# A change to a kernel

A Trainium2 kernel in raw Bass. Each change is traced through the code before it is run; then its result is given, and at the end why.

## The inputs

From the reference program:

~~~python
kernel_name = 'mk_recurrent_d2_jaxref_r4_5d888d'
~~~

The reference program's inputs, by name, type and shape:

~~~text
L0_attn_x: float32 [4, 2048, 256]
L0_attn_A_log: float32 [256, 16]
L0_attn_W_delta: float32 [256, 256]
L0_attn_b_delta: float32 [256]
L0_attn_W_B: float32 [256, 16]
L0_attn_W_C: float32 [256, 16]
L0_attn_D_skip: float32 [256]
L0_attn_norm_weight: float32 [256]
L0_ffn_Ws1: float32 [256, 128]
L0_ffn_Ws2: float32 [128, 256]
L0_ffn_W1: float32 [8, 256, 128]
L0_ffn_W2: float32 [8, 128, 256]
L0_ffn_Wr: float32 [256, 8]
L1_attn_Wq: float32 [256, 256]
L1_attn_bq: float32 [256]
L1_attn_Wk: float32 [256, 256]
L1_attn_bk: float32 [256]
L1_attn_Wv: float32 [256, 256]
L1_attn_bv: float32 [256]
L1_attn_Wp: float32 [256, 256]
L1_attn_bp: float32 [256]
L1_attn_lambda_q1: float32 [8, 1, 16]
L1_attn_lambda_k1: float32 [8, 1, 16]
L1_attn_lambda_q2: float32 [8, 1, 16]
L1_attn_lambda_k2: float32 [8, 1, 16]
L1_ffn_Wg: float32 [8, 256]
L1_ffn_W1: float32 [8, 256, 1024]
L1_ffn_W2: float32 [8, 512, 256]
~~~

## The kernel

This version passes the check below. Parts that the changes do not touch are left out, as marked.

~~~python
import numpy as np
import concourse.bass as bass
from concourse import mybir
from contextlib import ExitStack
from collections import namedtuple
F32 = mybir.dt.float32
BF16 = mybir.dt.bfloat16
I32 = mybir.dt.int32
U32 = mybir.dt.uint32
ALU = mybir.AluOpType
ACT = mybir.ActivationFunctionType
AX_X = mybir.AxisListType.X
P = 128
B, L, D = 4, 2048, 256
NS = 16
T = B * L
KD = D // P
TILES = L // P
HALF = L // 2
BANK = 512
# ... lines 21 to 26 left out
def stage_sems(nc, ctx, stage, names):
    found = {n: ctx.enter_context(nc.semaphore(f"{stage}_{n}")) for n in names.split()}
    def clear():
        nums = sorted(x.num for x in found.values())
        first = nums[0]
        for n, after in zip(nums, nums[1:] + [None]):
            if after != n + 1:
                nc.sync.sem_clear(range(first, n + 1))
                first = after
        nc.all_engine_barrier()
    return named(clear=clear, **found)
def prepare_batch(nc, b, io, m):
    with ExitStack() as ctx:
        s = stage_sems(nc, ctx, "prepare_batch", "x_in0 x_in1 x_in2 x_in3 zeroed stats mv root rstd ms root2 rr x0 xr turned evac_a evac_d z zb t_abs t_exp t_ln sp th delta lnd sq u bc bcx p1 r1 p2 r2")
        x0, xr = m.nat, m.work[:, 0:4096].rearrange("p (i d) -> p i d", i=TILES)
        t1 = m.work[:, 4096:8192].rearrange("p (k t) -> p k t", k=KD)
        bcx, r1 = m.work[0:96, 8192:10240], m.work[0:96, 10240:12288]
        p2 = m.work[0:96, 12288:13312].bitcast(BF16)
        stats, mv, sm = m.stats, m.mv, m.small
        x_in = (s.x_in0, s.x_in1, s.x_in2, s.x_in3)
        with nc.Block() as block:
            @block.sync
            def _(sp):
                for g in range(4):
                    sp.dma_start(m.x[:, bass.ts(g, 4), :], io.x[bass.ts(b, 1), bass.ts(g, BANK), :].rearrange("o (i p) d -> p (o i) d", p=P)).then_inc(x_in[g], 16)
# ... lines 52 to 56 left out
            def _(dve):
# ... lines 58 to 66 left out
                dve.tensor_tensor(sm[:, 2, :], sm[:, 1, :], sm[:, 1, :], ALU.mult).then_inc(s.ms, 1)
                dve.wait_ge(s.ms, 1)
                dve.wait_ge(s.mv, TILES)
                dve.tensor_tensor(sm[:, 3, :], sm[:, 2, :], mv[:, :, 1], ALU.mult).then_inc(s.ms, 1)
                for i in range(TILES + 2):
                    if i < TILES:
                        dve.tensor_scalar(x0[:, i, :], m.x[:, i, :], mv[:, i, 0:1], sm[:, 1, i:i + 1],
                                          ALU.subtract, ALU.mult).then_inc(s.x0, 1)
# ... lines 75 to 77 left out
                    if i >= 2:
                        dve.wait_ge(s.rr, 1)
                        dve.wait_ge(s.x0, i - 1)
                        dve.tensor_scalar(xr[:, i - 2, :], x0[:, i - 2, :], sm[:, 5, i - 2:i - 1], None, ALU.mult).then_inc(s.xr, 1)
                for g in range(4):
                    for k in range(KD):
                        dve.wait_ge(s.turned, g * KD + k + 1)
                        dve.tensor_scalar(m.xrT[:, k, bass.ts(g, BANK)], m.bank[g * KD + k][:, :], m.nw[:, k:k + 1],
                                          None, ALU.mult).then_inc(s.evac_d, 1)
                for k in range(KD):
                    dve.wait_ge(s.zb, 4 * (k + 1))
                    dve.scalar_tensor_tensor(t1[:, k, :], m.lnd[:, k, :], -1.0, m.lnd[:, k, :], ALU.mult, ALU.max).then_inc(s.t_abs, 1)
                for k in range(KD):
                    dve.wait_ge(s.t_ln, k + 1)
                    dve.scalar_tensor_tensor(m.lnd[:, k, :], m.lnd[:, k, :], 0.0, t1[:, k, :], ALU.max, ALU.add).then_inc(s.sp, 1)
                dve.wait_ge(s.p1, 1)
                dve.tensor_tensor(r1, bcx, m.bc3[:], ALU.subtract).then_inc(s.r1, 1)
                for k in range(KD):
                    dve.wait_ge(s.th, k + 1)
                    dve.tensor_scalar(m.lnd[:, k, :], m.lnd[:, k, :], HALFSPAN, CENTER, ALU.mult, ALU.add).then_inc(s.delta, 1)
# ... lines 98 to 100 left out
                dve.tensor_copy(m.bc3[32:64, :], r1[32:64, :]).then_inc(s.r2, 1)
                dve.wait_ge(s.r2, 2)
                dve.tensor_copy(m.bc3[64:96, :], bcx[64:96, :]).then_inc(s.r2, 1)
                for k in range(KD):
                    dve.wait_ge(s.sq, k + 1)
                    dve.tensor_tensor(m.u[:, k, :], t1[:, k, :], m.xrT[:, k, :], ALU.mult).then_inc(s.u, 1)
            @block.scalar
            def _(act):
                act.wait_ge(s.mv, TILES)
                act.activation(sm[:, 0, :], mv[:, :, 1], ACT.Sqrt, bias=m.eps[:, 0:1]).then_inc(s.root, 1)
                act.wait_ge(s.ms, 2)
                act.activation(sm[:, 4, :], sm[:, 3, :], ACT.Sqrt, bias=m.eps[:, 1:2]).then_inc(s.root2, 1)
                for j in range(8):
                    k, g = j // 4, j % 4
                    act.wait_ge(s.z, j + 1)
                    act.activation(m.lnd[:, k, bass.ts(g, BANK)], m.bank[j][:, :], ACT.Identity,
                                   bias=m.bd[:, k:k + 1]).then_inc(s.zb, 1)
                    if j == 5:
                        act.wait_ge(s.t_abs, 1)
                        act.activation(t1[:, 0, :], t1[:, 0, :], ACT.Exp, scale=-1.0).then_inc(s.t_exp, 1)
                act.wait_ge(s.t_exp, 1)
                act.activation(t1[:, 0, :], t1[:, 0, :], ACT.Ln, bias=1.0).then_inc(s.t_ln, 1)
                act.wait_ge(s.t_abs, 2)
                act.activation(t1[:, 1, :], t1[:, 1, :], ACT.Exp, scale=-1.0).then_inc(s.t_exp, 1)
                act.wait_ge(s.t_exp, 2)
                act.activation(t1[:, 1, :], t1[:, 1, :], ACT.Ln, bias=1.0).then_inc(s.t_ln, 1)
                for g in range(4):
                    act.wait_ge(s.bc, g + 1)
                    act.copy(bcx[:, bass.ts(g, BANK)], m.bank[g][0:96, :]).then_inc(s.bcx, 1)
                act.wait_ge(s.bcx, 4)
                act.copy(m.bc3[:], bcx).then_inc(s.p1, 1)
                for k in range(KD):
                    act.wait_ge(s.sp, k + 1)
                    act.activation(m.lnd[:, k, :], m.lnd[:, k, :], ACT.Tanh, scale=1.0 / HALFSPAN, bias=m.eps[:, 2:3]).then_inc(s.th, 1)
                act.wait_ge(s.r1, 1)
                act.copy(p2, r1).then_inc(s.p2, 1)
                for k in range(KD):
                    act.wait_ge(s.delta, k + 1)
                    act.activation(m.lnd[:, k, :], m.lnd[:, k, :], ACT.Ln).then_inc(s.lnd, 1)
                for k in range(KD):
                    act.wait_ge(s.lnd, k + 1)
                    act.activation(t1[:, k, :], m.lnd[:, k, :], ACT.Exp, scale=0.5).then_inc(s.sq, 1)
                for n in range(8):
                    g, k = n // KD, n % KD
                    act.wait_ge(s.turned, 8 + n + 1)
                    act.copy(m.x0T[:, k, bass.ts(g, BANK)], m.bank[4 + n % 4][:, :]).then_inc(s.evac_a, 1)
            @block.tensor
            def _(pe):
                for g in range(4):
                    pe.wait_ge(s.xr, 4 * g + 4)
                    for k in range(KD):
                        for q in range(4):
                            t = pe.transpose(m.bank[g * KD + k][:, bass.ts(q, P)], xr[:, 4 * g + q, bass.ts(k, P)], m.ident[:])
                        t.then_inc(s.turned, 1)
                for j in range(8):
                    k, g = j // 4, j % 4
                    pe.wait_ge(s.evac_d, max(KD * (g + 1), j + 1))
                    for c in range(KD):
                        mm = pe.matmul(m.bank[j][:, :], m.wd[:, c, bass.ts(k, P)], m.xrT[:, c, bass.ts(g, BANK)],
                                       start=(c == 0), stop=(c == KD - 1))
                    mm.then_inc(s.z, 1)
                for g in range(4):
                    pe.wait_ge(s.zb, g + 1)
                    for c in range(KD):
                        mm = pe.matmul(m.bank[g][0:96, :], m.wbc[:, c, :], m.xrT[:, c, bass.ts(g, BANK)],
                                       start=(c == 0), stop=(c == KD - 1))
                    mm.then_inc(s.bc, 1)
                for n in range(8):
                    g, k = n // KD, n % KD
                    pe.wait_ge(s.x0, 4 * g + 4)
                    if n < 4:
                        pe.wait_ge(s.zb, 4 + n + 1)
                    else:
                        pe.wait_ge(s.evac_a, n - 3)
                    for q in range(4):
# ... lines 176 to 307 stand in the diff
        s = stage_sems(nc, ctx, "routed", "hid relu sq out acc")
        relu = [m.work[:, bass.ts(n, BANK)] for n in range(4)]
        sq = [m.work[:, bass.ts(n, BANK)] for n in range(4, 8)]
        with nc.Block() as block:
            @block.tensor
            def _(pe):
                for g in range(4):
                    for c in range(KD):
                        mm = pe.matmul(m.bank[g][:, :], m.w1[:, c, :], m.x0T[:, c, bass.ts(g, BANK)],
                                       start=(c == 0), stop=(c == KD - 1))
                    mm.then_inc(s.hid, 1)
                for i in range(TILES):
                    pe.wait_ge(s.sq, i // 4 + 1)
                    if i >= 4:
                        pe.wait_ge(s.acc, i - 3)
                    pe.matmul(m.bank[4 + i % 4][:, 0:D], sq[i // 4][:, bass.ts(i % 4, P)], m.w2[:],
                              start=True, stop=True).then_inc(s.out, 1)
            @block.scalar
            def _(act):
                for g in range(4):
                    act.wait_ge(s.hid, g + 1)
                    act.activation(relu[g], m.bank[g][:, :], ACT.Relu).then_inc(s.relu, 1)
                    act.wait_ge(s.relu, g + 1)
                    act.activation(sq[g], relu[g], ACT.Square).then_inc(s.sq, 1)
            @block.vector
            def _(dve):
                for i in range(TILES):
                    dve.wait_ge(s.out, i + 1)
                    dve.scalar_tensor_tensor(m.nat[:, i, :], m.bank[4 + i % 4][:, 0:D], m.prob[:, i, bass.ds(e, 1)],
                                             m.nat[:, i, :], ALU.mult, ALU.add).then_inc(s.acc, 1)
        s.clear()
def shared_expert(nc, m):
    with ExitStack() as ctx:
        s = stage_sems(nc, ctx, "shared", "logit top diff ex s1 s2 prob pmax count flag hid relu sq out acc")
        lg, top, t = m.lg, m.top, m.small
        relu = [m.work[:, bass.ts(n, BANK)] for n in range(4)]
        sq = [m.work[:, bass.ts(n, BANK)] for n in range(4, 8)]
        with nc.Block() as block:
            @block.tensor
            def _(pe):
                for i in range(TILES):
                    for c in range(KD):
                        mm = pe.matmul(m.bank[2][:, bass.ts(i, E0)], m.x0T[:, c, bass.ts(i, P)], m.wr[:, c, :],
                                       start=(c == 0), stop=(c == KD - 1))
                mm.then_inc(s.logit, 1)
                for g in range(4):
                    if g >= 2:
                        pe.wait_ge(s.relu, g - 1)
                    for c in range(KD):
                        mm = pe.matmul(m.bank[g % 2], m.ws1[:, c, :], m.x0T[:, c, bass.ts(g, BANK)],
                                       start=(c == 0), stop=(c == KD - 1))
                    mm.then_inc(s.hid, 1)
# ... lines 360 to 368 left out
            def _(dve):
# ... lines 370 to 377 left out
                dve.tensor_scalar(t[:, 2, :], t[:, 1, :], 1.0, None, ALU.add).then_inc(s.s1, 1)
                dve.wait_ge(s.s1, 1)
                dve.tensor_scalar(t[:, 3, :], t[:, 2, :], 1.0, None, ALU.is_equal).then_inc(s.s2, 1)
                for i in range(TILES):
                    dve.wait_ge(s.s2, 1)
                    dve.tensor_scalar(m.prob[:, i, :], lg[:, i, :], top[:, i, 0:1], t[:, 3, i:i + 1],
                                      ALU.is_equal, ALU.mult).then_inc(s.prob, 1)
# ... lines 385 to 401 left out
def load_expert(nc, w1, w2, m):
    with ExitStack() as ctx:
        s = stage_sems(nc, ctx, "load_expert", "w_in")
# ... lines 405 to 411 left out
def finish_batch(nc, b, io, m):
    with ExitStack() as ctx:
        s = stage_sems(nc, ctx, "finish_batch", "turned sig silu g x1 stats mv root rstd xn turned2 evac stored")
        sig = m.work[:, 0:4096].rearrange("p (i d) -> p i d", i=TILES)
        xn = m.work[:, 4096:8192].rearrange("p (i d) -> p i d", i=TILES)
        stats, mv, sm = m.stats, m.mv, m.small
        with nc.Block() as block:
            @block.scalar
            def _(act):
                for g in range(4):
                    act.activation(sig[:, bass.ts(g, 4), :], m.nat[:, bass.ts(g, 4), :], ACT.Sigmoid).then_inc(s.sig, 1)
                def evac(g):
                    for k in range(KD):
                        act.wait_ge(s.turned2, g * KD + k + 1)
                        act.copy(m.x0T[:, k, bass.ts(g, BANK)], m.bank[g * KD + k][:, :]).then_inc(s.evac, 1)
                for g in range(4):
                    act.wait_ge(s.mv, 4 * (g + 1))
                    act.activation(sm[:, 0, bass.ts(g, 4)], mv[:, bass.ts(g, 4), 1], ACT.Sqrt, bias=m.eps[:, 0:1]).then_inc(s.root, 1)
# ... lines 430 to 434 left out
            def _(pool):
                for g in range(4):
                    four = bass.ts(g, 4)
                    pool.wait_ge(s.sig, g + 1)
                    pool.tensor_tensor(sig[:, four, :], sig[:, four, :], m.nat[:, four, :], ALU.mult).then_inc(s.silu, 1)
            @block.tensor
            def _(pe):
                for i in range(TILES):
                    if i >= 8:
                        pe.wait_ge(s.g, i - 7)
                    for k in range(KD):
                        t = pe.transpose(m.bank[i % 8][:, bass.ts(k, P)], m.sT[:, k, bass.ts(i, P)], m.ident[:])
                    t.then_inc(s.turned, 1)
                for g in range(4):
                    pe.wait_ge(s.xn, 4 * g + 4)
                    for k in range(KD):
                        pe.wait_ge(s.g, 8 + g * KD + k + 1)
                        for q in range(4):
                            t = pe.transpose(m.bank[g * KD + k][:, bass.ts(q, P)], xn[:, 4 * g + q, bass.ts(k, P)], m.ident[:])
                        t.then_inc(s.turned2, 1)
            @block.vector
            def _(dve):
                def sums(g):
                    dve.wait_ge(s.silu, g + 1)
                    for i in range(4 * g, 4 * g + 4):
                        dve.wait_ge(s.turned, i + 1)
                        dve.tensor_tensor(sig[:, i, :], sig[:, i, :], m.bank[i % 8][:, 0:D], ALU.mult).then_inc(s.g, 1)
                    for i in range(4 * g, 4 * g + 4):
                        dve.wait_ge(s.g, i + 1)
                        dve.tensor_tensor(m.x[:, i, :], m.x[:, i, :], sig[:, i, :], ALU.add).then_inc(s.x1, 1)
# ... lines 465 to 470 left out
                def norm(g):
# ... lines 472 to 474 left out
                    for i in range(4 * g, 4 * g + 4):
                        dve.wait_ge(s.mv, i + 1)
                        dve.tensor_scalar(xn[:, i, :], m.x[:, i, :], mv[:, i, 0:1], sm[:, 1, i:i + 1],
                                          ALU.subtract, ALU.mult).then_inc(s.xn, 1)
# ... lines 479 to 484 left out
            def _(sp):
# ... lines 486 to 493 left out
                for g in range(2):
                    sp.wait_ge(s.evac, 4 * (g + 1))
                    for k in range(KD):
                        sp.dma_start(io.xnT[bass.ts(b, 1), k, :, bass.ts(g, 2 * BANK)].rearrange("o p t -> p (o t)"),
                                     m.x0T[:, k, bass.ts(g, 2 * BANK)]).then_inc(s.stored, 16)
                sp.wait_ge(s.stored, 16 * 8)
        s.clear()
def build_first_layer(nc, io):
    with ExitStack() as ctx:
        t = {}
        def sb(name, shape, dt=F32):
            made = ctx.enter_context(nc.sbuf_tensor("l0_" + name, shape, dt))
# ... lines 506 to 509 left out
        sb("xrT", [P, KD, L])
        sb("lnd", [P, KD, L])
        sb("u", [P, KD, L])
        sb("sT", [P, KD, L])
        sb("work", [P, 16 * HALF])
        sb("bc3", [96, L], BF16)
        sb("sel", [96, 2 * NS * P], BF16)
        sb("ident", [P, P])
        sb("dskip", [P, KD, P])
# ... lines 519 to 524 left out
        sb("nw", [P, KD]); sb("bd", [P, KD]); sb("ds", [P, KD])
        sb("alog", [P, KD, NS]); sb("ainv", [P, KD, NS]); sb("adec", [P, KD, NS])
        sb("carry", [P, KD, NS])
# ... lines 528 to 531 left out
        s = stage_sems(nc, ctx, "build_first_layer", "w_in const_ready")
        with ExitStack() as c2:
            with nc.Block() as block:
                @block.sync
                def _(sp):
                    cols = [(m.wd, io.W_delta.rearrange("(c p) n -> p c n", p=P)), (m.wr, io.Wr.rearrange("(c p) n -> p c n", p=P)),
                            (m.alog, io.A_log.rearrange("(c p) n -> p c n", p=P)), (m.ident, io.ident), (m.sel, io.sel),
                            (m.ws1, io.Ws1.rearrange("(c p) f -> p c f", p=P)), (m.ws2, io.Ws2)]
                    for r in range(3):
                        cols.append((m.wbc[:, :, 32 * r:32 * r + NS], io.W_B.rearrange("(c p) n -> p c n", p=P)))
                        cols.append((m.wbc[:, :, 32 * r + NS:32 * r + 32], io.W_C.rearrange("(c p) n -> p c n", p=P)))
                    with nc.allow_non_contiguous_dma(reason="three columns of 128 numbers"):
                        for t, v in ((m.nw, io.norm_weight), (m.bd, io.b_delta), (m.ds, io.D_skip)):
                            sp.dma_start(t, v.rearrange("(c p) -> p c", p=P)).then_inc(s.w_in, 16)
                        for t, v in cols:
                            sp.dma_start(t, v).then_inc(s.w_in, 16)
                    sp.wait_ge(s.w_in, 16 * (3 + len(cols)))
                @block.vector
                def _(dve):
                    dve.memset(m.ones, 1.0)
                    dve.memset(m.zero, 0.0)
                    dve.memset(m.eps[:, 0:1], LN_EPS)
                    dve.memset(m.eps[:, 1:2], RMS_EPS)
                    dve.memset(m.eps[:, 2:3], -CENTER / HALFSPAN)
                    dve.wait_ge(s.w_in, 16 * 16)
                    for k in range(KD):
                        dve.tensor_scalar(m.dskip[:, k, :], m.ident[:], m.ds[:, k:k + 1], None, ALU.mult)
                    dve.tensor_scalar(m.ainv[:], m.alog[:], -1.0, LN2, ALU.mult, ALU.add)
                    dve.tensor_scalar(m.adec[:], m.alog[:], -0.5, LN2 / 2, ALU.mult, ALU.add)
        s.clear()
        ps = ctx.enter_context(nc.psum_tensor("l0_ps", [P, 8, BANK], F32))
        t["bank"] = [ps[:, i, :] for i in range(8)]
        t["pair"] = [ps[:, 2 * i:2 * i + 2, :] for i in range(4)]
# ... lines 565 to 572 stand in the diff
                with nc.Fori(0, E0) as e:
                    load_expert(nc, io.W1[bass.ts(e, 1), :, :].rearrange("o d f -> (o d) f"),
                                io.W2[bass.ts(e, 1), :, :].rearrange("o f d -> (o f) d"), m)
                    routed_expert(nc, e, m)
            finish_batch(nc, b, io, m)
E1, I1 = 8, 512
CAP = int(T * 2 * 1.25 / E1)
SLOTS = E1 * CAP
ROWS = 512
BLOCKS = CAP // ROWS
FAR = float(1 << 20)
def route_batch(nc, b, j, io, m):
    with ExitStack() as ctx:
        s = stage_sems(nc, ctx, f"route{j}", "xt_in x_in logit lg top idx chain counts base_ok gates kept")
        lg, top, idx, fidx = m.lg, m.top, m.idx, m.fidx
        oh, pos, base, tmp = m.oh, m.pos, m.base, m.tmp
        with nc.Block() as block:
            @block.sync
            def _(sp):
                for k in range(KD):
                    sp.dma_start(m.xT[:, k, :], io.xnT[bass.ts(b, 1), k, :, :].rearrange("o p t -> p (o t)")).then_inc(s.xt_in, 16)
                sp.dma_start(m.xn[:, j, :, :], io.xn[bass.ts(b, 1), :, :].rearrange("o (i p) d -> p (o i) d", p=P)).then_inc(s.x_in, 16)
                sp.wait_ge(s.x_in, 16)
                sp.wait_ge(s.gates, 4)
                sp.dma_start(io.places[bass.ts(b, 1), :, :, :].rearrange("o p k i -> (o p) k i"), m.gidx).then_inc(s.kept, 16)
# ... lines 598 to 600 left out
            def _(pe):
                pe.wait_ge(s.xt_in, 32)
                for i in range(TILES):
                    for c in range(KD):
                        mm = pe.matmul(m.bank[0][:, bass.ts(i, E1)], m.xT[:, c, bass.ts(i, P)], m.wg[:, c, :],
                                       start=(c == 0), stop=(c == KD - 1))
                mm.then_inc(s.logit, 1)
# ... lines 608 to 611 left out
            def _(dve):
# ... lines 613 to 632 left out
                then(dve.tensor_tensor(oh[:, 2, :, :], oh[:, 0, :, :], oh[:, 1, :, :], ALU.add))
# ... lines 634 to 636 left out
                for e in range(E1):
                    dve.tensor_tensor_scan(base[:, e, 1:TILES + 1], m.ones[:, 0:TILES], m.count[:, e, :], base[:, e, 0:1],
                                           ALU.mult, ALU.add).then_inc(s.chain, 1)
                n[0] += E1
                dve.wait_ge(s.chain, n[0])
                then(dve.tensor_tensor(pos, base[:, :, 0:TILES].rearrange("p e i -> p i e"),
                                       m.bank[1][:, 0:TILES * E1].rearrange("p (i e) -> p i e", e=E1), ALU.add))
                for k in range(2):
                    place, keep, slot, near = (tmp[:, 4 * k + q, :] for q in range(4))
                    then(dve.tensor_tensor(oh[:, k, :, :], oh[:, k, :, :], pos, ALU.mult))
                    then(dve.tensor_reduce(place, oh[:, k, :, :], AX_X, ALU.add))
                    then(dve.tensor_scalar(keep, place, float(CAP), None, ALU.is_lt))
                    then(dve.scalar_tensor_tensor(slot, fidx[:, k, :], float(CAP), place, ALU.mult, ALU.add))
                    then(dve.scalar_tensor_tensor(slot, keep, -FAR, slot, ALU.mult, ALU.add))
                    then(dve.tensor_scalar(m.sidx[:, j, k, :], slot, FAR, None, ALU.add))
                    then(dve.tensor_scalar(near, place, float(CAP - 1), None, ALU.min))
                    then(dve.scalar_tensor_tensor(near, fidx[:, k, :], float(CAP), near, ALU.mult, ALU.add))
# ... lines 654 to 658 left out
                    dve.tensor_tensor(m.gate[:, k, :], m.gate[:, k, :], keep, ALU.mult).then_inc(s.gates, 1)
            @block.scalar
            def _(act):
                for k in range(2):
                    act.wait_ge(s.base_ok, k + 1)
                    act.activation(m.gate[:, k, :], m.diff[:, k, :], ACT.Sigmoid).then_inc(s.gates, 1)
# ... lines 665 to 674 left out
def run_experts(nc, io, m):
    with ExitStack() as ctx:
        s = stage_sems(nc, ctx, "exp", "w0 w1 x0 x1 turned xt hid gelu prod out y st0 st1 wfree")
        wl, xl, st = (s.w0, s.w1), (s.x0, s.x1), (s.st0, s.st1)
        TURN, HID = [m.bank[0], m.bank[1]], [m.pair[1], m.pair[2]]
        Y = m.pair[3]
        T0, X0, H0, G0, O0, Y0, S0 = 4, 2, 8, 2, 4, 2, 16
        PER = 2 * BLOCKS
        with nc.Block() as block:
            @block.sync
            def _(sp):
                def weights(e, buf):
                    sp.dma_start(m.w1[:, buf, :, :], io.eW1[bass.ds(e, 1), :, :].rearrange("o (c p) f -> p (o c) f", p=P)).then_inc(wl[buf], 16)
                    sp.dma_start(m.w2[:, buf, :, :], io.eW2[bass.ds(e, 1), :, :].rearrange("o (c p) d -> p (o c) d", p=P)).then_inc(wl[buf], 16)
                def rows_out(n, c):
                    sp.wait_ge(s.y, 2 * n + 2 + Y0)
                    sp.dma_start(io.yd[bass.ds(n * ROWS, ROWS), :].rearrange("(i p) d -> p i d", p=P), m.yout[:, c % 2, :, :]).then_inc(st[c % 2], 16)
# ... lines 692 to 694 left out
                with sp.Fori(0, E1 // 2) as g:
                    for e in range(2):
                        sp.wait_ge(s.wfree, 2 * g + e + 1)
                        weights((2 * g + e + 1) % E1, 1 - e)
                        for c in range(e * BLOCKS, (e + 1) * BLOCKS):
# ... lines 700 to 702 left out
                            sp.dma_start(m.xin[:, (c + 1) % 2, :, :], io.xd[bass.ds(nxt * ROWS, ROWS), :].rearrange("(i p) d -> p i d", p=P)).then_inc(xl[(c + 1) % 2], 16)
# ... lines 704 to 709 left out
            def _(pe):
# ... lines 711 to 714 left out
                def turn(n, c, loads):
                    pe.wait_ge(xl[c % 2], loads)
                    pe.wait_ge(s.xt, 2 * n - 2 + 2 + X0)
                    for k in range(KD):
                        for q in range(4):
                            t = pe.transpose(TURN[k][:, bass.ts(q, P)], m.xin[:, c % 2, q, bass.ts(k, P)], m.ident)
                        t.then_inc(s.turned, 1)
                def hidden(n, c, e, mt):
                    pe.wait_ge(s.prod, 4 * n + mt - 1 + G0)
                    for half in range(2):
                        for k in range(KD):
                            col = half * I1 + mt * P
                            mm = pe.matmul(HID[mt % 2][:, half, :], m.w1[:, e, k, col:col + P], m.xt[:, c % 2, k, :],
                                           start=(k == 0), stop=(k == KD - 1))
                    mm.then_inc(s.hid, 1)
                def outputs(n, c, e):
                    for k in range(4):
                        pe.wait_ge(s.prod, 4 * n + k + 1 + G0)
                        for r in range(4):
                            if k == 0 and r % 2 == 0:
                                pe.wait_ge(s.y, 2 * n + r // 2 - 1 + Y0)
                            mm = pe.matmul(Y[:, r // 2, (r % 2) * D:(r % 2 + 1) * D], m.ht[:, c % 2, k, bass.ts(r, P)], m.w2[:, e, k, :],
                                           start=(k == 0 and r % 2 == 0), stop=(k == 3), skip_group_check=True)
                            if k == 3 and r % 2:
                                mm.then_inc(s.out, 1)
# ... lines 740 to 756 left out
            def _(act):
                act.sem_inc(s.xt, X0)
                def evac(n, c):
                    act.wait_ge(s.hid, 4 * n - 4 + H0)
                    for k in range(KD):
                        act.wait_ge(s.turned, 2 * n + k + 1 + T0)
                        act.copy(m.xt[:, c % 2, k, :], TURN[k]).then_inc(s.xt, 1)
                act.wait_ge(s.hid, H0)
                for k in range(KD):
                    act.wait_ge(s.turned, k + 1 + T0)
                    act.copy(m.xt[:, 0, k, :], TURN[k]).then_inc(s.xt, 1)
# ... lines 768 to 776 left out
            def _(dve):
# ... lines 778 to 781 left out
                with dve.Fori(0, E1 // 2) as g:
                    for c in range(PER):
                        n = PER * g + c
                        dve.wait_ge(s.out, 2 * n - 2 + O0)
                        for mt in range(4):
                            dve.wait_ge(s.gelu, 4 * n + mt + 1)
                            dve.tensor_tensor(m.ht[:, c % 2, mt, :], m.g[:, mt % 2, :], HID[mt % 2][:, 1, :], ALU.mult).then_inc(s.prod, 1)
# ... lines 789 to 793 left out
def build_second_ffn(nc, io):
    with ExitStack() as ctx:
# ... lines 796 to 801 left out
        sb("ident", [P, P])
        sb("gidx", [P, 2, TILES], U32); sb("gate", [P, 2, TILES])
        m = named(**t)
        with ExitStack() as c2:
# ... lines 806 to 813 left out
            s = stage_sems(nc, c2, "ff_load", "w_in")
# ... lines 815 to 848 left out
STACK = 6 * HD
# ... lines 850 to 853 left out
def project_batch(nc, b, io, m):
    with ExitStack() as ctx:
        s = stage_sems(nc, ctx, "project", "x0 x1 x2 x3 proj out p1 r1 p2 p3 v v_out stored")
        full, r1, parts = m.full, m.r1, (m.p1, m.p2, m.p3)
        UNITS = 2 * KD
        x_in = (s.x0, s.x1, s.x2, s.x3)
        with nc.Block() as block:
            @block.sync
            def _(sp):
                for g in range(4):
                    for k in range(KD):
                        sp.dma_start(m.xT[:, k, bass.ts(g, BANK)], io.xnT[bass.ts(b, 1), k, :, bass.ts(g, BANK)].rearrange("o p t -> p (o t)")).then_inc(x_in[g], 16)
# ... lines 866 to 879 left out
                sp.wait_ge(s.stored, 16 * (1 + 3 * UNITS))
            @block.tensor
            def _(pe):
                for i in range(TILES):
# ... lines 884 to 887 left out
                    for c in range(KD):
                        mm = pe.matmul(m.bank[i % 8][:, 0:D], m.xT[:, c, bass.ts(i, P)], m.wv[:, c, :],
                                       start=(c == 0), stop=(c == KD - 1))
                    mm.then_inc(s.v, 1)
                for u in range(UNITS):
                    w, k = u // KD, u % KD
                    for g in range(4):
# ... lines 895 to 899 left out
                        for c in range(KD):
                            mm = pe.matmul(m.bank[n % 8], (m.wq, m.wk)[w][:, c, bass.ts(k, P)], m.xT[:, c, bass.ts(g, BANK)],
                                           start=(c == 0), stop=(c == KD - 1))
                        mm.then_inc(s.proj, 1)
            @block.scalar
            def _(act):
                for u in range(UNITS + 1):
                    if u < UNITS:
                        w, k = u // KD, u % KD
                        for g in range(4):
                            n = 4 * u + g
                            act.wait_ge(s.proj, n + 1)
                            act.activation(full[:, u, bass.ts(g, BANK)], m.bank[n % 8], ACT.Identity, bias=(m.bq, m.bk)[w][:, k:k + 1]).then_inc(s.out, 1)
                        act.wait_ge(s.out, 4 * (u + 1))
                        act.copy(m.p1[:, u, :], full[:, u, :]).then_inc(s.p1, 1)
                    if u:
                        act.wait_ge(s.r1, u)
                        act.copy(m.p2[:, u - 1, :], r1[:, u - 1, :]).then_inc(s.p2, 1)
            @block.vector
            def _(dve):
                for i in range(TILES):
                    dve.wait_ge(s.v, i + 1)
                    dve.tensor_tensor(m.v[:, :, i, 0:HD], m.bank[i % 8][:, 0:D].rearrange("p (h d) -> p h d", d=HD),
                                      m.bv.rearrange("p (h d) -> p h d", d=HD), ALU.add).then_inc(s.v_out, 1)
# ... lines 924 to 932 left out
def combine_experts(pool, io, m):
# ... lines 934 to 937 left out
    with pool.Fori(0, B) as b:
# ... lines 939 to 941 left out
        pool.tensor_tensor(m.gate, m.gate_in, m.units, ALU.mult).then_inc(m.gate_ready, 1)
        for part in range(PARTS):
# ... lines 944 to 952 left out
            pool.tensor_tensor(m.y, m.y, gates, ALU.mult).then_inc(m.gated, 1)
            pool.wait_ge(m.gated, done + 1)
            pool.tensor_tensor(m.fsum, m.y[:, 0, :, :], m.y[:, 1, :, :], ALU.add).then_inc(m.summed, 1)
# ... lines 956 to 959 left out
def attend(nc, io, m):
    with ExitStack() as ctx:
        s = stage_sems(nc, ctx, "att", "init loaded v_loaded score ex av o_copy o2 ring ring_free mpart mfin mneg mhi mlo mrow rec a_out")
# ... lines 963 to 966 left out
        ROUND, QUARTER, LAG = 4, 256, 6
        with nc.Block() as block:
            @block.sync
            def _(sp):
                def load(h, buf):
                    src_q, src_k = io.qp.rearrange("b h n d t -> (b h) n d t"), io.kp.rearrange("b h n d t -> (b h) n d t")
                    row = 0
                    for (q0, nq), (k0, nk) in zip(PARTS_Q, PARTS_K):
                        sp.dma_start(m.qs[row:row + HD * nq, buf, :],
                                     src_q[bass.ds(h, 1), q0:q0 + nq, :, :].rearrange("o n d t -> (o n d) t")).then_inc(s.loaded, 16)
                        for r in range(nq):
                            sp.dma_start(m.ks[row + HD * r:row + HD * (r + 1), buf, :],
                                         src_k[bass.ds(h, 1), k0, :, :].rearrange("o d t -> (o d) t")).then_inc(s.loaded, 16)
                        row += HD * nq
                def load_v(h, buf):
                    sp.dma_start(m.vst[:, buf, :, :], io.vp.rearrange("b h p t -> (b h) p t")[bass.ds(h, 1), :, :].rearrange("o p (i c) -> p (o i) c", c=32)).then_inc(s.v_loaded, 16)
                def rows(step, half, buf):
                    sp.wait_ge(s.mlo, step + 1)
# ... lines 985 to 1018 left out
            def _(pe):
# ... lines 1020 to 1023 left out
                def turn(n, wait, mf):
                    pe.wait_ge(s.mfin, mf)
                    pe.wait_ge(s.ring_free, wait)
                    pe.transpose(ring[n % 2][0:8, 0:P], m.mx[:], m.ident[:]).then_inc(s.ring, 1)
                def values(r, quarter, par):
                    cols = slice(QUARTER * (quarter % 2), QUARTER * (quarter % 2 + 1))
                    for q in range(ROUND):
                        kt = ROUND * r + q
                        mm = pe.matmul(O[32 * q:32 * q + 32, quarter // 2, cols], m.vst[:, par, kt, :], m.E[:, kt, bass.ts(quarter, QUARTER)],
                                       start=(r == 0 and quarter % 2 == 0), stop=(r == 3), skip_group_check=True)
                    if quarter % 2:
                        mm.then_inc(s.av, 1)
                def normalise(t, n, wait, t1):
                    pe.wait_ge(s.o_copy, t1)
                    pe.wait_ge(s.ring_free, wait)
                    for i in range(8):
                        mm = pe.matmul(ring[n % 2][:, 17 * i:17 * i + 17], m.osb[:, bass.ts(i, P)], m.selsum[:], start=True, stop=True)
                    mm.then_inc(s.ring, 1)
# ... lines 1042 to 1058 left out
                def step(h, t, j, half):
                    local = 0
                    nxt = (j + 1) % 4
                    def w():
                        return PRO + NRING * t + local + 1
                    pe.wait_ge(s.mrow, 32 * (t + 1))
                    if half == 0:
                        pe.wait_ge(s.loaded, LOAD * (h + 2))
                        pe.wait_ge(s.v_loaded, 16 * (h + 1))
                    for kt in range(KT):
                        pe.wait_ge(s.ex, 16 * t + kt - 2 + 1 + EX0)
                        for hf in range(2):
                            mm = pe.matmul(S[kt % 2][:, hf, :], m.ks[0:STACK + 2, j, bass.ts(kt, P)],
                                           m.qs[0:STACK + 2, j, half * QB + hf * BANK:half * QB + (hf + 1) * BANK],
                                           start=True, stop=True)
                        mm.then_inc(s.score, 1)
                        peak(8 * half + kt // 2, 2 * kt % 4, nxt, PRO + local, w())
                        local += 1
                        if kt == 3:
                            turn(PRO + local, w(), t + 2)
                            local += 1
                        if kt == 9:
                            normalise(t, PRO + local, w(), 2 * t + 2)
                            local += 1
                        r, quarter = (kt - LAG) // ROUND % ROUND, (kt - LAG) % ROUND
                        if quarter == 0:
                            pe.wait_ge(s.ex, 16 * t + ROUND * ((kt - LAG) // ROUND + 1) + EX0)
                        if r == 0 and quarter % 2 == 0:
                            pe.wait_ge(s.o_copy, 2 * t + quarter // 2 + 1)
                        values(r, quarter, (j if half or kt >= LAG else j + 1) % 2)
                        peak(8 * half + kt // 2, 2 * kt % 4 + 1, nxt, PRO + local, w())
                        local += 1
                    assert local == NRING
# ... lines 1092 to 1101 left out
            def _(act):
                act.sem_inc(s.ex, EX0)
                def copy_out(t, bank):
                    act.wait_ge(s.av, 8 * t + 2 + bank + AV0)
                    act.wait_ge(s.o2, t + 1)
                    act.copy(m.osb[:, bass.ts(bank, BANK)], O[:, bank, :]).then_inc(s.o_copy, 1)
                def step(t):
                    for kt in range(KT):
                        act.wait_ge(s.score, 16 * t + kt + 1)
                        if kt % ROUND == 0:
                            act.wait_ge(s.av, 8 * t + 2 * (kt // ROUND) - 3 + AV0)
                        act.activation(m.E[:, kt, :], S[kt % 2].rearrange("p a b -> p (a b)"), ACT.Exp, scale=SCALE).then_inc(s.ex, 1)
                        if kt in (3, 5):
                            copy_out(t, kt // 2 - 1)
# ... lines 1116 to 1121 left out
            def _(dve):
# ... lines 1123 to 1128 left out
                def last(t, ready):
                    dve.wait_ge(s.ring_free, ready + RF0)
                    dve.tensor_reduce(m.mx[:], m.mpart[:].rearrange("p (i c) -> p i c", c=4), AX_X, ALU.max).then_inc(s.mfin, 1)
                def turn(t, n, ready, rows_out):
# ... lines 1133 to 1135 left out
                    dve.tensor_scalar(m.mneg[:], ring[n % 2][0:8, 0:P], -1.0, None, ALU.mult).then_inc(s.ring_free, 1)
# ... lines 1137 to 1163 left out
                def step(h, t, half):
                    local = 0
                    dve.wait_ge(s.mfin, t + 2)
                    for job in range(32):
                        peak(job, PRO + local, PRO + NRING * t + local + 1)
                        local += 1
                        if job == 6:
                            turn(t + 1, PRO + local, PRO + NRING * t + local + 1, 32 * (t + 1))
                            local += 1
                        if job == 18:
                            normalise(h + half, 1 - half, t, PRO + local, PRO + NRING * t + local + 1)
                            local += 1
                    last(t, PRO + NRING * t + local)
# ... lines 1177 to 1182 left out
def output_batch(nc, b, io, m):
    with ExitStack() as ctx:
        s = stage_sems(nc, ctx, "output", "f_in x_in mix turned evac out s_out sig silu prod sum stored")
        PARTS = TILES // FT
        with nc.Block() as block:
            @block.vector
            def _(dve):
                for g in range(PARTS):
                    for k in range(KD):
                        src = m.A[:, bass.ds(b * H1 + 1 + 8 * k, 8), :, :]
                        for i in range(FT * g, FT * (g + 1)):
                            dst = m.mix[:, i, bass.ts(k, P)].rearrange("p (h d) -> p h d", d=HD)
# ... lines 1195 to 1220 left out
            def _(pe):
# ... lines 1222 to 1227 left out
                for i in range(TILES):
# ... lines 1229 to 1231 left out
                    for c in range(KD):
                        mm = pe.matmul(m.bank[i % 8][:, 0:D], m.outT[:, c, bass.ts(i, P)], m.wp[:, c, :],
# ... lines 1234 to 1263 left out
        sb("ident", [P, P])
# ... lines 1265 to 1356 left out
def kernel(**inputs):
# ... lines 1358 to 1381 left out
    sel = np.zeros((3, 2 * NS, 2 * NS, P), np.float32)
# ... lines 1383 to 1406 left out
~~~

## The check

Each version is built for the chip and then run in the instruction-level simulator with its race detector on. The run must end, and the outputs must be finite and agree with the reference within bounds. A version can fail by a data race, a semaphore race, a deadlock, NaN or inf, wrong values, a read of memory that it has not written, or a refusal by the build. The simulator fills memory that was never written with NaN and refuses most reads of bytes that still belong to an earlier tile. The race detector takes semaphore waits and drains, with what follows from them, as order. Queue order serves between TensorE's matmuls and transposes, except in the row-tile case below; on another engine it does not order a compute instruction's write after an earlier compute instruction's read, whatever the distance. It also counts as data races, when nothing orders them, two engines on one PSUM bank and 32-partition quadrant, reads included; two matmuls from different row tiles of one tiling mode into one bank and quadrant; and two Pool instructions in which different Q7 cores both read or both write the same 16 partitions, the cores being counted from each operand's start partition. A wait on an engine's compute instruction covers its earlier compute instructions. Most reads of SBUF or PSUM bytes last written under another tensor's name are refused, padding included.

## Change 1, to the kernel above

~~~diff
--- before.py
+++ after.py
@@ -176,132 +176,145 @@
                         t = pe.transpose(m.bank[4 + n % 4][:, bass.ts(q, P)], x0[:, 4 * g + q, bass.ts(k, P)], m.ident[:])
                     t.then_inc(s.turned, 1)
         s.clear()
-def scan_half(nc, half, m):
+UNITS = 2 * KD * NS
+def scan_batch(nc, m):
     with ExitStack() as ctx:
-        s = stage_sems(nc, ctx, f"scan{half}", "bc_psum bc_sbuf inv decay w bx h hc y_added carried y_out")
+        s = stage_sems(nc, ctx, "scan", "b_psum c_psum b_sbuf inv decay wa wb bx h hc y_added carried y_out")
         work = lambda n: m.work[:, bass.ts(n, HALF)]
-        Bs, Cs = [work(0), work(1)], [work(2), work(3)]
-        inv, dec, w, bx, h, hc = ([work(4 + 2 * n), work(5 + 2 * n)] for n in range(6))
-        y = [m.pair[0], m.pair[1]]
-        pB, pC = m.pair[2], m.pair[3]
-        t0 = half * HALF
-        last = NS - 1
+        inv, w, bx, h, hc = ([work(2 * n), work(2 * n + 1)] for n in range(5))
+        Bs = [m.work[:, 10 * HALF:10 * HALF + BANK], m.work[:, 10 * HALF + BANK:11 * HALF]]
+        flat = lambda pair: pair[:].rearrange("p a b -> p (a b)")
+        y, pC, pB, pdec = m.pair[0], m.pair[1], m.pair[2], m.pair[3]
+        LO, HI = slice(0, BANK), slice(BANK, HALF)
+        def unit(i):
+            half, k, n = i // (KD * NS), i // NS % KD, i % NS
+            return half * HALF, k, n
         with nc.Block() as block:
             @block.tensor
             def _(pe):
-                def spread(n, it):
-                    pe.wait_ge(s.bc_sbuf, 2 * it)
-                    for dst, row in ((pB, n), (pC, n + NS)):
-                        for q in range(2):
-                            mm = pe.matmul(dst[:, q, :], m.sel[:, bass.ts(row, P)], m.bc3[:, t0 + BANK * q:t0 + BANK * (q + 1)],
-                                           start=True, stop=True)
-                        mm.then_inc(s.bc_psum, 1)
-                def add(it):
-                    for k in range(KD):
-                        pe.wait_ge(s.hc, 2 * it + k + 1)
-                        for q in range(2):
-                            mm = pe.matmul(y[k][:, q, :], m.ident[:], hc[k][:, bass.ts(q, BANK)],
-                                           start=False, stop=True, skip_group_check=True)
-                        mm.then_inc(s.y_added, 1)
-                for dst, row in ((pB, 0), (pC, NS)):
+                def spread(dst, row, t0):
                     for q in range(2):
                         mm = pe.matmul(dst[:, q, :], m.sel[:, bass.ts(row, P)], m.bc3[:, t0 + BANK * q:t0 + BANK * (q + 1)],
                                        start=True, stop=True)
-                    mm.then_inc(s.bc_psum, 1)
-                for k in range(KD):
+                    return mm
+                def spread_b(i):
+                    t0, k, n = unit(i)
+                    if i:
+                        pe.wait_ge(s.wa, i)
+                        pe.wait_ge(s.b_sbuf, i)
+                    spread(pB, n, t0).then_inc(s.b_psum, 1)
+                def spread_c(i):
+                    t0, k, n = unit(i)
+                    if i:
+                        pe.wait_ge(s.hc, i)
+                    spread(pC, n + NS, t0).then_inc(s.c_psum, 1)
+                def skip(i):
+                    t0, k, n = unit(i)
+                    if i:
+                        pe.wait_ge(s.y_out, i // NS)
                     for q in range(2):
-                        pe.matmul(y[k][:, q, :], m.dskip[:, k, :], m.xrT[:, k, t0 + BANK * q:t0 + BANK * (q + 1)],
+                        pe.matmul(y[:, q, :], m.dskip[:, k, :], m.xrT[:, k, t0 + BANK * q:t0 + BANK * (q + 1)],
                                   start=True, stop=True)
-                spread(1, 1)
-                with pe.Fori(0, NS - 2) as n:
-                    spread(n + 2, n + 2)
-                    add(n)
-                add(NS - 2)
-                add(NS - 1)
+                spread_b(0)
+                spread_c(0)
+                spread_b(1)
+                spread_b(2)
+                for i in range(UNITS):
+                    if i + 3 < UNITS:
+                        spread_b(i + 3)
+                    if i + 1 < UNITS:
+                        spread_c(i + 1)
+                    if i % NS == 0:
+                        skip(i)
+                    pe.wait_ge(s.hc, i + 1)
+                    for q in range(2):
+                        mm = pe.matmul(y[:, q, :], m.ident[:], hc[i % 2][:, bass.ts(q, BANK)],
+                                       start=False, stop=True, skip_group_check=True)
+                    mm.then_inc(s.y_added, 1)
             @block.scalar
             def _(act):
-                def bc_out(it, j):
-                    act.wait_ge(s.bc_psum, 2 * it + 1)
-                    act.wait_ge(s.w, 2 * it - 2)
-                    act.copy(Bs[j], pB[:].rearrange("p a b -> p (a b)")).then_inc(s.bc_sbuf, 1)
-                    act.wait_ge(s.bc_psum, 2 * it + 2)
-                    act.wait_ge(s.hc, 2 * it - 2)
-                    act.copy(Cs[j], pC[:].rearrange("p a b -> p (a b)")).then_inc(s.bc_sbuf, 1)
-                def decays(n, it, first=False):
-                    for k in range(KD):
-                        if not first:
-                            act.wait_ge(s.bx, 2 * it - 1 + k)
-                        act.activation(inv[k], m.lnd[:, k, t0:t0 + HALF], ACT.Sigmoid, scale=-1.0,
-                                       bias=m.ainv[:, k, bass.ds(n, 1)]).then_inc(s.inv, 1)
-                        if not first:
-                            act.wait_ge(s.h, 2 * it - 1 + k)
-                        act.activation(dec[k], m.lnd[:, k, t0:t0 + HALF], ACT.Tanh, scale=-0.5,
-                                       bias=m.adec[:, k, bass.ds(n, 1)]).then_inc(s.decay, 1)
-                for it in range(2):
-                    act.wait_ge(s.bc_psum, 2 * it + 1)
-                    act.copy(Bs[it], pB[:].rearrange("p a b -> p (a b)")).then_inc(s.bc_sbuf, 1)
-                    act.wait_ge(s.bc_psum, 2 * it + 2)
-                    act.copy(Cs[it], pC[:].rearrange("p a b -> p (a b)")).then_inc(s.bc_sbuf, 1)
-                    decays(it, it, first=(it == 0))
-                with act.Fori(1, NS // 2) as pair:
-                    for j in range(2):
-                        bc_out(2 * pair + j, j)
-                        decays(2 * pair + j, 2 * pair + j)
-                act.wait_ge(s.y_added, 2 * NS)
-                for k in range(KD):
-                    act.copy(m.sT[:, k, t0:t0 + HALF], y[k][:].rearrange("p a b -> p (a b)")).then_inc(s.y_out, 1)
+                def b_out(i):
+                    act.wait_ge(s.b_psum, i + 1)
+                    if i >= 2:
+                        act.wait_ge(s.wb, i - 1)
+                    act.copy(Bs[i % 2], pB[:, 1, :]).then_inc(s.b_sbuf, 1)
+                def inverse(i):
+                    t0, k, n = unit(i)
+                    if i >= 2:
+                        act.wait_ge(s.bx, i - 1)
+                    act.activation(inv[i % 2], m.lnd[:, k, t0:t0 + HALF], ACT.Sigmoid, scale=-1.0,
+                                   bias=m.ainv[:, k, n:n + 1]).then_inc(s.inv, 1)
+                def decay(i):
+                    t0, k, n = unit(i)
+                    if i:
+                        act.wait_ge(s.h, i)
+                    act.activation(flat(pdec), m.lnd[:, k, t0:t0 + HALF], ACT.Tanh, scale=-0.5,
+                                   bias=m.adec[:, k, n:n + 1]).then_inc(s.decay, 1)
+                def carry(i):
+                    t0, k, n = unit(i)
+                    if t0 == 0:
+                        act.wait_ge(s.h, i + 1)
+                        act.copy(m.carry[:, k, n:n + 1], h[i % 2][:, HALF - 1:HALF]).then_inc(s.carried, 1)
+                def y_out(i):
+                    t0, k, n = unit(i)
+                    act.wait_ge(s.y_added, i + 1)
+                    act.copy(m.sT[:, k, t0:t0 + HALF], flat(y)).then_inc(s.y_out, 1)
+                for i in range(2):
+                    b_out(i)
+                    inverse(i)
+                for i in range(UNITS + 1):
+                    if i < UNITS:
+                        decay(i)
+                    if i:
+                        carry(i - 1)
+                    if i + 2 < UNITS:
+                        b_out(i + 2)
+                        inverse(i + 2)
+                    if i >= NS and i % NS == 1:
+                        y_out(i - 2)
+                y_out(UNITS - 1)
             @block.gpsimd
             def _(pool):
-                def inputs(it, j, first=False):
-                    for k in range(KD):
-                        pool.wait_ge(s.bc_sbuf, 2 * it + 1)
-                        if not first:
-                            pool.wait_ge(s.bx, 2 * it - 1 + k)
-                        pool.tensor_tensor(w[k], m.u[:, k, t0:t0 + HALF], Bs[j], ALU.mult).then_inc(s.w, 1)
-                def carry(n, it):
-                    if half:
-                        return
-                    for k in range(KD):
-                        pool.wait_ge(s.h, 2 * it + k + 1)
-                        pool.tensor_copy(m.carry[:, k, bass.ds(n, 1)], h[k][:, HALF - 1:HALF]).then_inc(s.carried, 1)
-                inputs(0, 0, first=True)
-                inputs(1, 1)
-                carry(0, 0)
-                with pool.Fori(1, NS // 2) as pair:
-                    for j in range(2):
-                        it = 2 * pair + j
-                        inputs(it, j)
-                        carry(it - 1, it - 1)
-                carry(last, last)
+                for i in range(UNITS):
+                    t0, k, n = unit(i)
+                    pool.wait_ge(s.b_sbuf, i + 1)
+                    if i >= 2:
+                        pool.wait_ge(s.bx, i - 1)
+                    pool.tensor_tensor(w[i % 2][:, HI], m.u[:, k, t0 + BANK:t0 + HALF], Bs[i % 2], ALU.mult).then_inc(s.wb, 1)
+                    pool.wait_ge(s.wa, i + 1)
+                    pool.wait_ge(s.wb, i + 1)
+                    pool.wait_ge(s.inv, i + 1)
+                    if i >= 2:
+                        pool.wait_ge(s.h, i - 1)
+                    pool.tensor_tensor(bx[i % 2], w[i % 2], inv[i % 2], ALU.mult).then_inc(s.bx, 1)
             @block.vector
             def _(dve):
-                def step(n, it, j, first=False):
-                    for k in range(KD):
-                        dve.wait_ge(s.inv, 2 * it + k + 1)
-                        dve.wait_ge(s.w, 2 * it + k + 1)
-                        if not first:
-                            dve.wait_ge(s.h, 2 * it - 1 + k)
-                        dve.tensor_tensor(bx[k], w[k], inv[k], ALU.mult).then_inc(s.bx, 1)
-                    for k in range(KD):
-                        dve.wait_ge(s.bx, 2 * it + k + 1)
-                        dve.wait_ge(s.decay, 2 * it + k + 1)
-                        if not first:
-                            dve.wait_ge(s.hc, 2 * it - 1 + k)
-                            if not half:
-                                dve.wait_ge(s.carried, 2 * it - 1 + k)
-                        dve.tensor_tensor_scan(h[k], dec[k], bx[k], m.carry[:, k, bass.ds(n, 1)] if half else 0.0,
-                                               ALU.mult, ALU.add).then_inc(s.h, 1)
-                    for k in range(KD):
-                        dve.wait_ge(s.h, 2 * it + k + 1)
-                        dve.wait_ge(s.bc_sbuf, 2 * it + 2)
-                        if not first:
-                            dve.wait_ge(s.y_added, 2 * it - 1 + k)
-                        dve.tensor_tensor(hc[k], h[k], Cs[j], ALU.mult).then_inc(s.hc, 1)
-                step(0, 0, 0, first=True)
-                step(1, 1, 1)
-                with dve.Fori(1, NS // 2) as pair:
-                    for j in range(2):
-                        step(2 * pair + j, 2 * pair + j, j)
+                def weigh(i):
+                    t0, k, n = unit(i)
+                    dve.wait_ge(s.b_psum, i + 1)
+                    if i >= 2:
+                        dve.wait_ge(s.bx, i - 1)
+                    dve.tensor_tensor(w[i % 2][:, LO], m.u[:, k, t0:t0 + BANK], pB[:, 0, :], ALU.mult).then_inc(s.wa, 1)
+                weigh(0)
+                weigh(1)
+                for i in range(UNITS):
+                    t0, k, n = unit(i)
+                    dve.wait_ge(s.bx, i + 1)
+                    dve.wait_ge(s.decay, i + 1)
+                    if i >= 2:
+                        dve.wait_ge(s.hc, i - 1)
+                        dve.wait_ge(s.carried, min(i - 1, KD * NS))
+                    if t0 and i < KD * NS + 2:
+                        dve.wait_ge(s.carried, i - KD * NS + 1)
+                    dve.tensor_tensor_scan(h[i % 2], flat(pdec), bx[i % 2], m.carry[:, k, n:n + 1] if t0 else 0.0,
+                                           ALU.mult, ALU.add).then_inc(s.h, 1)
+                    if i + 2 < UNITS:
+                        weigh(i + 2)
+                    dve.wait_ge(s.h, i + 1)
+                    dve.wait_ge(s.c_psum, i + 1)
+                    if i >= 2:
+                        dve.wait_ge(s.y_added, i - 1)
+                    dve.tensor_tensor(hc[i % 2], h[i % 2], flat(pC), ALU.mult).then_inc(s.hc, 1)
         s.clear()
 def routed_expert(nc, e, m):
     with ExitStack() as ctx:
@@ -565,8 +578,7 @@
         m = named(**t)
         with nc.Fori(0, B) as b:
             prepare_batch(nc, b, io, m)
-            scan_half(nc, 0, m)
-            scan_half(nc, 1, m)
+            scan_batch(nc, m)
             shared_expert(nc, m)
             taken = nc.values_load(m.taken, min_val=0, max_val=P)
             with nc.If(taken > 0):
~~~

### Trace

**Step 1, hunks in order.**
- `scan_half` becomes `scan_batch`, with a module name `UNITS = 2 * KD * NS` = 64. The unit order is half, then k, then n.
- Semaphores are now b_psum, c_psum, b_sbuf, inv, decay, wa, wb, bx, h, hc, y_added, carried and y_out.
- `m.work` now holds inv, w, bx, h and hc (two slots each, HALF blocks 0 to 9) and two half-size Bs in block 10.
- PSUM: y = banks 0-1, pC = 2-3, pB = 4-5, pdec = 6-7.
- PE: one y pair, with `spread_b` running three units ahead and `spread_c` one.
- ACT: copies only bank 5 of pB, writes the decay into PSUM, and takes over the carry copy.
- Pool: does the HI half of w, then bx.
- DVE: does the LO half of w straight from bank 4, then the scan, then hc.
- The caller makes one `scan_batch(nc, m)` call in place of two half calls.

**Step 2, names and space.** `project_batch` assigns its own local `UNITS`, so the module value does not reach it. `m.work` has 16*HALF columns and the highest used is 11*HALF. Bs slots are 10*HALF..+512 and +512..11*HALF, which are disjoint, and every slot goes by the name of `work`. No tensor is added.

**Step 3, operand legality.** `weigh` reads u from SBUF and `pB[:, 0, :]` from PSUM. The scan reads `flat(pdec)` from PSUM and bx from SBUF. hc reads h from SBUF and `flat(pC)` from PSUM. The Trainium skill warns that a VectorE instruction given two PSUM tensor inputs reads the second as zeros; each of these has one. The Pool operands w, u, Bs, inv and bx are all SBUF, so its ban on PSUM is respected. ACT writes pdec as fp32, a 4-byte dtype. Shapes: w LO is 512 against u's 512 and bank 4's 512; HI is 512 against Bs's 512; the scan is 1024 throughout.

**Step 4, pB.** Can PE overwrite it early? `spread_b(i)` waits `wa >= i` and `b_sbuf >= i`, that is, `weigh(i-1)` and `b_out(i-1)` finished. Unit 3 waits for 3 and 3. Readers wait `b_psum >= i + 1`, incremented by the q=1 matmul, which covers q=0. DVE reads bank 4 and ACT reads bank 5, so these two never share a bank. `pB[:, 1, :]` starts at t0+BANK, matching Pool's `t0 + BANK:t0 + HALF`.

**Step 5, pdec has only one slot.** `decay(i)` waits `h >= i`, so scan(i-1) has finished reading banks 6-7. Scan(i) waits `decay >= i + 1`. Strict alternation; ACT and DVE never overlap there.

**Step 6, pC and y.** `spread_c(i)` waits `hc >= i`, so the product of unit i-1 is done. hc(i) waits `c_psum >= i + 1`. For y, `skip(16)` waits `y_out >= 1`. ACT calls `y_out(i - 2)` at i=17, 33 and 49, hence units 15, 31 and 47, and finally 63. Each waits `y_added >= i + 1`: 16, 32, 48, 64. `skip` at 0, 16, 32, 48 waits nothing, 1, 2, 3. No add of unit 16 can precede the copy, because it follows `skip(16)` in PE's order. `skip` starts both banks with start=True over all 128 partitions, then adds use start=False, and no other start lands in banks 0-1. Accumulation holds. sT gets k=0, k=1 for half 0, then the same for half 1; `unit(15)`=(0,0,15), `unit(31)`=(0,1,15), `unit(47)`=(1024,0,15).

**Step 7, SBUF slots of two.**
- w LO: `weigh(i)` waits `bx >= i - 1`, so Pool's product i-2 is over. w HI has the same wait.
- bx(i) waits wa, wb and inv at i+1, plus `h >= i - 1` for its own slot.
- inv(i) waits `bx >= i - 1`; Bs(i) waits `wb >= i - 1`.
- h(i): the scan waits `hc >= i - 1`, and `carried >= min(i-1, 32)` for the ACT reader. At i=33 that is 32; beyond it no carry copy happens, since `carry` acts only when `t0 == 0`.
- hc(i) waits `y_added >= i - 1`, the add of unit i-2.

The same-engine hazards also need waits: DVE's hc(i) reading h waits `h >= i + 1`, and Pool waits wb on its own HI write. Both are present. Successive Pool operands all start at partition 0 across 128 partitions, so each core keeps its own rows.

**Step 8, carry values.** Unit 0 stores column (k=0, n=0) and unit 32 reads (0,0). Before scan 32 come waits of min(31,32)=31 and 32-32+1=1; before scan 33, 32. Beyond that all 32 are written. Is it a stall? Carry(30) sits in ACT iteration 31, before decay(32) in iteration 32, so scan 32 is reachable. The initial value is 0.0 for half 0.

**Step 9, deadlock at the start.** PE does b(0), c(0), then b(1) waits weigh(0) and b_out(0), both needing only b_psum 1. b(2) waits weigh(1) and b_out(1), likewise free. Pool makes wb and bx for unit 0. ACT iteration 0: decay(0), b_out(2) with b_psum 3 and wb 1, inverse(2) with bx 1. DVE: scan(0), weigh(2) with b_psum 3, bx 1, then hc(0) with c_psum 1. PE iteration 0: b(3) needs wa 3 and b_sbuf 3, both supplied; c(1) needs hc 1.

**Step 10, middle trip i=16, where `skip` can block.** PE at 16: b(19) needs weigh(18) (DVE iteration 16, ahead of hc(16)) and b_out(18) (ACT iteration 16, needs b_psum 19 from PE iteration 15). c(17) needs hc 17, whose waits are c_psum 17 and y_added 15, both earlier. Then `skip(16)` wants y_out(15), at the end of ACT iteration 17. That iteration needs h 17 for decay(17) and carry(16), b_psum 20 (b(19), issued before the skip), wb 18, bx 18 and y_added 16. Pool unit 17 needs wa 18, inv 18 and h 16, all earlier. Nothing there depends on the blocked PE tail, so it clears. Trips 32 and 48 have the same shape.

**Step 11, last trip.** At i=61 `spread_b(64)` is skipped, and at 63 `spread_c` too. DVE's weigh stops at 63. ACT's iteration 64 runs only `carry(63)`, a no-op, then `y_out(63)` with y_added 64. Every queue ends.

**Step 12, semaphores.** Each is incremented by a single engine: bx by Pool, wa/h/hc by DVE, wb by Pool, carried/inv/decay/b_sbuf/y_out by ACT, b_psum/c_psum/y_added by PE. Waits count in order up to 64. `s.clear()` stands after the block as in other stages. The second call of the old stage disappears along with its semaphores, and no outside wait names them.

**Step 13, arithmetic.** w = u·B, bx = w·sigmoid, decay by Tanh, h by scan, h·C added to D·x: the same terms, with B and C read as the same fp32 values. Order of the sum over n is unchanged per k.

**Step 14, weighing.** No fault survives. The riskiest new access is the single-slot decay in banks 6-7, closed by `act.wait_ge(s.h, i)`; next is the skip into y, closed by `pe.wait_ge(s.y_out, i // NS)`. Some risk remains in the larger unrolled body and builder behaviour not visible here. The forecast is a pass.

Verdict before the run: it passes the check (chance of passing: 88 in 100).

### Result

The version passed the check. It also gave the right result on a Trainium2 chip.

## Why change 1 passed

A near version deadlocked:

~~~text
DeadlockException: Deadlock detected!
simulate(): machine quiescent with 13 timeline(s) still parked — deadlock:
  Core 0: PE waits for ACT, ACT waits for PE.
  The program has branches, so an instruction said to be still to come may never run.
  Core 0: PE is stuck at I-731 (Matmult, kernel.py:216): scan_y_out (Sem148) is 0 and must be >= 1. ACT I-1372 (TensorCopy, kernel.py:261) would add 1, but comes 3 instructions after I-1367, where ACT is stuck; 3 more instructions would add to it.
[cut]
~~~

From that version to this one:

~~~diff
--- before.py
+++ after.py
@@ -221,10 +221,10 @@
                 spread_b(2)
                 for i in range(UNITS):
-                    if i % NS == 0:
-                        skip(i)
                     if i + 3 < UNITS:
                         spread_b(i + 3)
                     if i + 1 < UNITS:
                         spread_c(i + 1)
+                    if i % NS == 0:
+                        skip(i)
                     pe.wait_ge(s.hc, i + 1)
                     for q in range(2):
~~~

The order that could most easily break is PE's at unit 16. `skip(16)` waits `y_out` 1. ACT gives that in `y_out(15)`, called in its iteration 17, after `b_out(19)`. `b_out(19)` waits `b_psum` 20, which only `spread_b(19)` supplies, in PE iteration 16.

In the passing version `spread_b(i + 3)` stands before `skip(i)`, so 20 is on its way before PE blocks. `spread_b(19)` itself waits `wa` 19 and `b_sbuf` 19, from `weigh(18)` and `b_out(18)`; neither needs the skip. `spread_c(17)` waits `hc` 17. That product needs `c_psum` 17 and `y_added` 15, both from earlier PE work. The cycle does not form.

The near version put `skip(i)` first. PE then stops with `spread_b(19)` behind it, and ACT stops on `b_psum` 20 before it can reach the copy. The message agrees: PE is stuck with `scan_y_out` at 0 needing 1, and the ACT TensorCopy that would add it comes 3 instructions after ACT's stuck one; 3 more would add later, matching units 31, 47 and 63. The printed part of the message does not name ACT's awaited semaphore; `b_psum` follows from the code. The deciding rule comes from the code: each engine here issues its waits in program order.

The trace in hindsight. Step 10 decided it: it traced `b(19)`, `c(17)`, `skip(16)` and ACT iteration 17, and noted `b_psum` 20 "issued before the skip", which is exactly what the near version breaks. Step 14 ranked that place only second, behind the single decay slot. The result settles the doubt in step 14 about the larger unrolled body and the builder: it built, ran and was right, and the chip run was right too. No deciding line was left out.

To carry over. When one engine's stream both produces ahead for another engine and waits for that engine's late output, check that every increment the other engine needs before that output is issued ahead of the wait, at the first trip where the wait is real (here unit 16).
